# A change to a kernel

A Trainium2 kernel in raw Bass. Each change is traced through the code before it is run; then its result is given, and at the end why.

## The inputs

From the reference program:

~~~python
kernel_name = 'mk_seq_postln_d2_jaxref_r8_7caa44'
~~~

The reference program's inputs, by name, type and shape:

~~~text
L0_attn_x: float32 [4, 512, 128]
L0_attn_W_qkv: float32 [128, 384]
L0_attn_b_qkv: float32 [384]
L0_attn_W_out: float32 [128, 128]
L0_attn_b_out: float32 [128]
L0_ffn_w_gate: float32 [16, 128]
L0_ffn_w1_e: float32 [16, 64, 128]
L0_ffn_w3_e: float32 [16, 64, 128]
L0_ffn_w2_e: float32 [16, 128, 64]
L0_ffn_w1_s: float32 [128, 128]
L0_ffn_w3_s: float32 [128, 128]
L0_ffn_w2_s: float32 [128, 128]
L1_attn_Wq: float32 [128, 128]
L1_attn_bq: float32 [128]
L1_attn_Wk: float32 [128, 128]
L1_attn_bk: float32 [128]
L1_attn_Wv: float32 [128, 128]
L1_attn_bv: float32 [128]
L1_attn_Wo: float32 [128, 128]
L1_attn_bo: float32 [128]
L1_attn_random_matrix: float32 [8, 32]
L1_ffn_W: float32 [128, 128]
L1_ffn_b: float32 [128]
L1_ffn_R: float32 [8, 128]
L1_ffn_A: float32 [8, 16, 128]
L1_ffn_B: float32 [8, 128, 16]
~~~

## The kernel

This version passes the check below. Parts that the changes do not touch are left out, as marked.

~~~python
from contextlib import ExitStack
import numpy as np
import concourse.bass as bass
from concourse import mybir
P = 128
F32 = mybir.dt.float32
BF16 = mybir.dt.bfloat16
ALU = mybir.AluOpType
ACT = mybir.ActivationFunctionType
X = mybir.AxisListType.X
NB, T, D = 4, 512, 128
NT = T // P
H, DH = 16, 8
HG = 4
NG = H // HG
GROUPS = NB * NG
KROW = 96
AHEAD = 2 * HG * NT + 4
E0, F0, EP = 16, 64, 8
E1, R1 = 8, 16
M1 = 32
HW = HG * DH
KVW = HW + 1
LN_EPS = 1e-5
TWO_ONES = float(np.array([0x3F803F80], np.uint32).view(np.float32)[0])
EARLY = dict(w_kq=4 * D, b_rope=4, cos=T, sin=T, w_v=D, ident=P, bv_row=D)
LATE = dict(w_out=D, bout_row=D, wg=E0, w1=E0 * F0, w3=E0 * F0, w2=EP * D, w1s=D, w3s=D, w2s=D, reset16=NT * E0,
            wqT=D, wkT=D, wv1=D, wo1=D, rbd=H * M1, bq_rep=P, bk_rep=P, bv1_row=D, bo1_row=D, mask=HW,
            lr=E1, la=E1 * R1, lw=D, lb=D, lb_row=D, reset8=NT * E1)
def columns(widths):
    at, out = 0, {}
    for name, n in widths.items():
        out[name] = (at, at + n)
        at += n
    return out, at
EARLY_AT, EARLY_N = columns(EARLY)
LATE_AT, LATE_N = columns(LATE)
def program(nc, x_in, xT_in, early_in, late_in, sel_in, identb_in, stack_dram, out):
    with ExitStack() as ctx:
        def sb(name, shape, dt=F32):
            return ctx.enter_context(nc.sbuf_tensor(name, shape, dt))
        def sem(name):
            return ctx.enter_context(nc.semaphore(name))
# ... lines 44 to 55 left out
        QS = [sb(f"QS{i}", [P, H, T], BF16) for i in range(2)]
        KS = [sb(f"KS{i}", [P, H, T], BF16) for i in range(2)]
        VA = [sb(f"VA{i}", [P, NT, H, 32]) for i in range(2)]
        probs = sb("probs", [P, 2, HG, T])
        OU = sb("OU", [P, 2, NG, T])
        negmax = sb("negmax", [P, 4, HG * NT])
        maxrem = sb("maxrem", [P, 2, HG * NT])
        maxq = sb("maxq", [P, 2, 3, HG * NT], BF16)
        maxp = sb("maxp", [3 * HG * NT, 2, P], BF16)
        rden = sb("rden", [P, NT, H])
# ... lines 66 to 77 left out
        VK = sb("VK", [P, NT, NG, KVW])
        KVB = sb("KVB", [P, 2, NG, HW])
# ... lines 80 to 88 left out
        QF = A1.rearrange("p (i c t) -> p i c t", i=2, c=NT)
        KF = B1[:, 0:4 * T].rearrange("p (n f) -> p n f", n=NT)
# ... lines 91 to 97 left out
        psum = ctx.enter_context(nc.psum_tensor("psum", [P, 8, 512], F32))
        ps = [psum[:, i, :] for i in range(8)]
        x_ld, res_ld, rope_ld, table_ld, early_ld, late_ld, init_pool, init_dve = (
            sem(n) for n in ("x_ld", "res_ld", "rope_ld", "table_ld", "early_ld", "late_ld", "init_pool", "init_dve"))
        sm_full, sm_free, s_full, exp_done, pv_done, o_evac = (
            sem(n) for n in ("sm_full", "sm_free", "s_full", "exp_done", "pv_done", "o_evac"))
        ps_full = [sem(f"ps_full{i}") for i in range(8)]
        rot0_done, rot_done, v_done, maxq_done, maxp_done, identb_ld = (
            sem(n) for n in ("rot0_done", "rot_done", "v_done", "maxq_done", "maxp_done", "identb_ld"))
        split_done = [sem(f"split_done{i}") for i in range(2)]
        parts_st = [sem(f"parts_st{i}") for i in range(2)]
        qk_ld = [sem(f"qk_ld{i}") for i in range(2)]
        qk_first = sem("qk_first")
        maxrow_ld = [sem(f"maxrow_ld{i}") for i in range(2)]
        attn_done, attnT_done, resT_done, x2T_done, x3T_done = (
            sem(n) for n in ("attn_done", "attnT_done", "resT_done", "x2T_done", "x3T_done"))
        sum_done = [sem(f"sum_done{k}") for k in range(4)]
        stat_done = [sem(f"stat_done{k}") for k in range(4)]
        rstd_done = [sem(f"rstd_done{k}") for k in range(4)]
        res_done = [sem(f"res_done{k}") for k in range(4)]
        expneg_done, cparts_done, cT_done = (sem(n) for n in ("expneg_done", "cparts_done", "cT_done"))
        tanh_done, gated_done, prod_done, hid_done, down_done = (
            sem(n) for n in ("tanh_done", "gated_done", "prod_done", "hid_done", "down_done"))
        dve_chain, pool_chain = (sem(n) for n in ("dve_chain", "pool_chain"))
        wr_done, row_done, kb_done, ks_ld, expq_done, qf_done, expk_done, kf_done, vk_done, kvb_done = (
            sem(n) for n in ("wr_done", "row_done", "kb_done", "ks_ld", "expq_done", "qf_done", "expk_done",
                             "kf_done", "vk_done", "kvb_done"))
        sums_done = [sem(f"sums_done{i}") for i in range(2)]
        floor_done, lh_done, lsub_done, lexp_done, gh_done, ghT_done, stored = (
            sem(n) for n in ("floor_done", "lh_done", "lsub_done", "lexp_done", "gh_done", "ghT_done", "stored"))
        bias_done = [sem(f"bias_done{k}") for k in range(4)]
        MISC = 7
        HALVES = GROUPS * NT * 2
        PAIRS = EP + 1
        last = NB - 1
        ropes = [("rope", b, m) for b in range(2) for m in range(4)]
        slots = [[] for _ in range(HALVES)]
        for b in range(NB):
            w = 32 * b
            for g in range(4):
                if 4 * b + g + 1 < GROUPS:
                    slots[max(0, w + 8 * g - 2)].append(("maxq", 4 * b + g + 1, 0))
                    slots[w + 8 * g].append(("max", 4 * b + g + 1, 0))
            if b + 1 < NB:
                slots[w + 2].append(("stacks", b + 1, 0))
                slots[w + 13].append(("val", b + 1, 0))
            if b + 2 < NB:
                for m, at in enumerate((7, 10, 17, 19)):
                    slots[w + at].append(("rope", b + 2, m))
                slots[w + 16].append(("split", b + 2, 0))
                slots[w + 24].append(("split", b + 2, 1))
                slots[w + 20].append(("store", b + 2, 0))
                slots[w + 28].append(("store", b + 2, 1))
            if b:
                for i, at in enumerate((1, 3, 5, 9)):
                    slots[w + at].append(("heads", b - 1, i))
                for kind, at in (("attnT", 12), ("proj", 15), ("norm", 24), ("resT", 26)):
                    slots[w + at].append((kind, b - 1, 0))
        slots[8].append(("late", 0, 0))
        for at, kind, b in ((1, "gate", 0), (16, "combine", 0), (17, "gate", 1), (31, "combine", 1)):
            slots[32 * last + at].append((kind, b, 0))
        beside = [[] for _ in range(NB * PAIRS + 12)]
        for at, kind, b, i in ((0, "gate", 2, 0), (0, "heads", 3, 0), (1, "heads", 3, 1), (2, "heads", 3, 2), (3, "heads", 3, 3),
                               (4, "attnT", 3, 0), (5, "wR", 0, 0), (5, "proj", 3, 0), (6, "wR", 0, 1), (7, "kb", 0, 0),
                               (7, "norm", 3, 0), (8, "combine", 2, 0), (8, "kb", 0, 1), (9, "resT", 3, 0),
                               (13, "gate", 3, 0), (20, "combine", 3, 0)):
            beside[at].append((kind, b, i))
        a_round = (("K", 0, 0), ("AT", 1, 0), ("K", 0, 1), ("Y1", 1, 0), ("K", 0, 2), ("ghT", 2, 0), ("K", 0, 3),
                   ("V", 0, 0), ("norm2", 1, 0), ("Y2", 2, 0), ("Q", 0, 0), ("Q", 0, 1), ("x3T", 1, 0), ("Q", 0, 2),
                   ("norm3", 2, 0), ("lg", 1, 0), ("Q", 0, 3), ("KV", 0, 0), ("O", 0, 1), ("O", 0, 0), ("OT", 0, 1),
                   ("OT", 0, 0))
        round_at = (4, 4, 5, 5, 5, 6, 6, 7, 7, 7, 8, 8, 9, 9, 9, 10, 10, 11, 12, 12, 12, 12)
        for n in range(NB):
            w = PAIRS * (n + 1)
            for at, kind in ((0, "chunk"), (1, "norm1"), (3, "x2T")):
                beside[w + at].append((kind, n, 0))
            if n + 1 < NB:
                for (kind, back, c), at in zip(a_round, round_at):
                    if n >= back:
                        beside[w + at].append((kind, n - back, c))
        layer2 = [s for one in beside[NB * PAIRS:] for s in one]
        del beside[NB * PAIRS:]
# ... lines 180 to 182 left out
        uses = [[] for _ in range(8)]
        in_misc = ("rope", "val", "max", "heads", "attnT", "proj", "resT", "gate", "combine", "wR", "kb", "x2T")
        uses[MISC] = [s for one in [[("val", 0, 0), ("max", 0, 0)]] + slots for s in one if s[0] in in_misc]
        for s in ropes:
            uses[s[2]].append(s)
        for i in range(NB * PAIRS):
            uses[i % 2].append(("gate_e", i, 0))
            uses[2 + i % 2].append(("up_e", i, 0))
            if i % PAIRS < EP:
                uses[4].append(("comb_e", i, 0))
        for b in range(NB):
            uses[5].append(("y_e", b, 0))
        bank_for = {"K": 2, "Q": 0, "V": 4, "KV": 5, "O": 5, "OT": 5, "AT": 7, "Y1": 4, "x3T": 7, "lg": 5, "ghT": 7, "Y2": 6, "x2T": 7}
        swap = 0
        for one in beside + [layer2]:
            for kind, b, c in one:
# ... lines 199 to 205 left out
                else:
                    bank = bank_for[kind] + (c % 2 if kind in ("K", "Q", "O", "OT") else 0)
                uses[bank].append((kind, b, c))
                if kind == "lg":
                    uses[7].append(("lh", b, 0))
        turn = {u: (bank, n) for bank in range(8) for n, u in enumerate(uses[bank])}
        def read_out(u):
# ... lines 213 to 216 left out
            return {"rope": (rot_done, 4 * (b - 1) + c + 1) if b else (rot0_done, c + 1), "val": (v_done, b + 1),
                    "max": (maxp_done, b + 1),
                    "heads": (attn_done, NT * b + c + 1), "attnT": (attnT_done, b + 1), "proj": (sum_done[0], b + 1),
                    "resT": (resT_done, b + 1), "gate": (expneg_done, b + 1), "combine": (cT_done, b + 1),
# ... lines 221 to 228 left out
        def sm_bank(u):
            return ps[(4, 5, 0, 1, 2, 3)[u % 6] if u < HG * NT else 4 + u % 2]
        def bank_of(u):
            return ps[turn[u][0]]
        def wait_free(eng, u):
            bank, n = turn[u]
            if n:
                eng.wait_ge(*read_out(uses[bank][n - 1]))
        def wait_full(eng, u):
            bank, n = turn[u]
            eng.wait_ge(ps_full[bank], n + 1 - sum(v[0] == "y_e" for v in uses[bank][:n]))
        def fullness(u):
            return ps_full[turn[u][0]]
        def wide(stack, first, end):
            return stack[first:end, :, :].rearrange("p h t -> p (h t)").bitcast(F32)
        def load_stack(eng, b, i, h0, h1, done):
            eng.wait_ge(parts_st[i], 48 * (b + 1))
            eng.dma_start((KS, QS)[i][b % 2][0:9 * DH, h0:h1, :], stack_dram[b, i, :, h0:h1, :]).then_inc(done, 16)
        block = ctx.enter_context(nc.Block())
        @block.sync
        def _(sp):
# ... lines 250 to 254 left out
            def store_parts(b, i):
                for p in range(3):
                    sp.wait_ge(split_done[i], 3 * b + p + 1)
                    rows_ = stack_dram[b, i].rearrange("(x y d) h t -> x y d h t", x=3, y=3)
                    rows_ = rows_[p] if i == 0 else rows_[:, p]
                    sp.dma_start(rows_.rearrange("c d h t -> (d h) c t"),
                                 parts[:, i, p, :].unsqueeze(1).to_broadcast([P, 3, T])).then_inc(parts_st[i], 16)
            def load_max(G):
                sp.wait_ge(maxp_done, G + 1)
                g = G % NG
                dst = QS[(G // NG) % 2][KROW:KROW + 3, HG * g:HG * (g + 1), :]
                sp.dma_start(dst.rearrange("i h (q t) -> i (h q) t", q=NT), maxp[:, G % 2, :])\
                    .then_inc(maxrow_ld[G % 2], 16)
# ... lines 268 to 281 left out
            for w in range(HALVES):
                for kind, a, m in slots[w]:
                    if kind == "max":
                        load_max(a)
                    if kind == "store":
                        store_parts(a, m)
            sp.wait_ge(kb_done, 2)
            for i in range(3):
                sp.dma_start(bias_stack[i:i + 1, :, :], bias_parts[0:1, :, i, :]).then_inc(ks_ld, 16)
            for b in range(NB):
                sp.wait_ge(res_done[3], b + 1)
                sp.dma_start(out[b * T:(b + 1) * T, :].rearrange("(n p) d -> p n d", p=P),
                             outb[:, b * NT:(b + 1) * NT, :]).then_inc(stored, 16)
            sp.wait_ge(stored, 16 * NB)
        @block.gpsimd
        def _(pool):
            n = [0]
            def link(ins):
                n[0] += 1
                ins.then_inc(pool_chain, 1)
                pool.wait_ge(pool_chain, n[0])
            def tt(o, a, b, op):
                return nc.gpsimd.tensor_tensor(out=o, in0=a, in1=b, op=op)
            def rope_split(b, i):
                v = rot[:, 2 * i, :]
                pool.wait_ge(rot_done, 4 * (b - 1) + 2 * i + 2)
                pool.wait_ge(parts_st[i], 48 * b)
                link(tt(v, v, c_["cos"], ALU.mult))
                link(tt(rot[:, 2 * i + 1, :], rot[:, 2 * i + 1, :], c_["sin"], ALU.mult))
                link(tt(v, v, rot[:, 2 * i + 1, :], ALU.add))
                nc.gpsimd.tensor_scalar(parts[:, i, 0, :], v, 1.0, None, ALU.mult).then_inc(split_done[i], 1)
            def rest_split(b, i):
                v = rot[:, 2 * i, :]
                pool.wait_ge(split_done[i], 3 * b + 1)
                link(tt(v, v, parts[:, i, 0, :], ALU.subtract))
                nc.gpsimd.tensor_scalar(parts[:, i, 1, :], v, 1.0, None, ALU.mult).then_inc(split_done[i], 1)
                pool.wait_ge(split_done[i], 3 * b + 2)
                tt(parts[:, i, 2, :], v, parts[:, i, 1, :], ALU.subtract).then_inc(split_done[i], 1)
            def split_max(G):
                pool.wait_ge(sm_free, HG * NT * (G + 1))
                if G >= 2:
                    wait_full(pool, ("max", G - 2, 0))
                v, r, o = negmax[:, G % 4, :], maxrem[:, G % 2, :], maxq[:, G % 2, :, :]
                link(nc.gpsimd.tensor_scalar(o[:, 0, :], v, 1.0, None, ALU.mult))
                link(tt(r, v, o[:, 0, :], ALU.subtract))
                link(nc.gpsimd.tensor_scalar(o[:, 1, :], r, 1.0, None, ALU.mult))
                tt(o[:, 2, :], r, o[:, 1, :], ALU.subtract).then_inc(maxq_done, 1)
            def deviation(k, b):
                pool.wait_ge(stat_done[k], b + 1)
                link(nc.gpsimd.tensor_scalar(var[:, b, :], mv[:, b, :, 1], LN_EPS, None, ALU.add))
                tt(rstd[:, b, :], var[:, b, :], minus_half[:, :], ALU.pow).then_inc(rstd_done[k], 1)
            def add_row(name, k, b):
                v = res[:, b * NT:(b + 1) * NT, :]
                tt(v, v, c_[name].unsqueeze(1).to_broadcast([P, NT, D]), ALU.add).then_inc(bias_done[k], 1)
            def beside_pool(kind, a, m):
                if kind == "rope" and m % 2 == 1 and a:
                    rope_split(a, m // 2)
                if kind == "split":
                    rest_split(a, m)
                if kind == "maxq":
                    split_max(a)
                if kind == "norm":
                    deviation(0, a)
                if kind == "norm1":
                    deviation(1, a)
                if kind == "norm2":
                    deviation(2, a)
                if kind == "norm3":
                    deviation(3, a)
                if kind == "x2T":
                    pool.wait_ge(x2T_done, a + 1)
                    add_row("bo1_row", 2, a)
                if kind == "x3T":
                    pool.wait_ge(x3T_done, a + 1)
                    add_row("lb_row", 3, a)
            link(nc.gpsimd.memset(minus_half[:, :], -0.5))
            nc.gpsimd.memset(wide(KS[0], 64, KROW), 0.0).then_inc(init_pool, 1)
            pool.wait_ge(init_pool, 1)
            link(nc.gpsimd.memset(wide(QS[1], 64, KROW), 0.0))
            link(nc.gpsimd.memset(wide(KS[1], 64, KROW), 0.0))
            nc.gpsimd.memset(wide(KS[1], KROW, P), TWO_ONES).then_inc(init_pool, 1)
            pool.wait_ge(init_pool, 2)
            pool.wait_ge(table_ld, 16)
            beside_pool("rope", 1, 1)
            beside_pool("split", 1, 0)
            for i in range(2):
                link(nc.gpsimd.memset(VA[i][:, :, :, DH + 1:], 0.0))
                nc.gpsimd.memset(VA[i][:, :, :, DH:DH + 1], 1.0).then_inc(init_pool, 1)
                pool.wait_ge(init_pool, i + 3)
            beside_pool("rope", 1, 3)
            beside_pool("split", 1, 1)
            link(nc.gpsimd.memset(onesb[:, :], 1.0))
            nc.gpsimd.memset(VK[:, :, :, :], 1.0).then_inc(init_pool, 1)
            pool.wait_ge(init_pool, 5)
            for w in range(HALVES):
                for s in slots[w]:
                    beside_pool(*s)
                if w == 7:
                    pool.wait_ge(res_ld, 16)
                    pool.wait_ge(late_ld, 32)
                if w % 32 == 7:
                    add_row("bout_row", 0, w // 32)
# ... lines 384 to 387 left out
        def _(pe):
            mm = nc.tensor.matmul
            tr = nc.tensor.transpose
            def scores_for_max(u):
                G, i = divmod(u, HG * NT)
                b, h, qt = G // NG, HG * (G % NG) + i // NT, i % NT
                if i == 0 and G == 0:
                    pe.wait_ge(qk_first, 32)
                if i == 0 and (G == 1 or G and G % NG == 0):
                    pe.wait_ge(qk_ld[b % 2], 32 * (b // 2 + 1))
                if G == 0 and u >= 6:
                    pe.wait_ge(sm_free, u - 5)
                if G:
                    pe.wait_ge(sm_free, u - 3 if u < HG * NT + 2 else u - 1)
                mm(sm_bank(u)[:, :], QS[b % 2][0:KROW, h, qt * P:(qt + 1) * P], KS[b % 2][0:KROW, h, :],
                   start=True, stop=True).then_inc(sm_full, 1)
            def scores(w):
# ... lines 405 to 407 left out
                if w == 0:
                    pe.wait_ge(init_dve, 3)
                    pe.wait_ge(sm_free, HG * NT)
                if kt == 0 and hf == 0:
                    pe.wait_ge(maxrow_ld[G % 2], 16 * (G // 2 + 1))
                if w >= 2:
# ... lines 414 to 419 left out
            def values(n, half):
# ... lines 421 to 423 left out
                if half == 0:
                    pe.wait_ge(exp_done, 2 * n + 2)
                    if n % (NG * NT) == 0:
                        pe.wait_ge(v_done, b + 1)
                        pe.wait_ge(init_pool, 4)
                    if kt == 0 and G:
                        pe.wait_ge(o_evac, G)
                for j in range(HG):
                    h = HG * (G % NG) + j
                    last_ = mm(ps[6][32 * j:32 * j + 32, q], VA[b % 2][:, kt, h, :], probs[:, n % 2, j, q],
                               start=(kt == 0 and half == 0), stop=(kt == NT - 1), tile_position=(0, 32 * j),
                               skip_group_check=True)
                if half:
                    last_.then_inc(pv_done, 1)
            def base_layer(b):
                for t in range(NT):
                    n = b * T + t * P
                    mm(bank_of(("Y2", b, 0))[:, t * P:(t + 1) * P], xT[:, n:n + P], c_["lw"], start=(t == 0), stop=False,
                       skip_group_check=True)
            def beside_pe(kind, b, m):
                if kind in ("norm", "norm1", "norm2", "norm3", "chunk", "stacks", "split", "store", "late", "maxq"):
                    return
                u = (kind, b, m)
                o = bank_of(u)
                def tile_of(t):
                    return xT[:, b * T + t * P:b * T + (t + 1) * P]
                def cols(t, n_=P):
                    return o[:, t * n_:(t + 1) * n_]
                if kind == "heads" and m == 0:
                    pe.wait_ge(o_evac, NG * (b + 1))
                if kind == "attnT":
# ... lines 455 to 467 left out
                if kind == "combine":
                    pe.wait_ge(cparts_done, b + 1)
                if kind == "K" and m == 0:
                    pe.wait_ge(x2T_done, b + 1)
                    pe.wait_ge(wr_done, 2)
# ... lines 473 to 476 left out
                if kind == "OT":
                    pe.wait_ge(sums_done[m], b + 1)
                if kind == "O" and m == 1:
                    pe.wait_ge(kvb_done, b + 1)
                    pe.wait_ge(qf_done, 4 * (b + 1))
# ... lines 482 to 488 left out
                if kind == "rope":
                    if b and m == 0:
                        pe.wait_ge(x_ld, 16 * min(b, 2))
                    last_ = mm(o[:, :], c_["w_kq"][:, m * D:(m + 1) * D], xT[:, b * T:(b + 1) * T], start=True, stop=True)
                if kind == "val":
                    if b == 2:
                        pe.wait_ge(x_ld, 32)
                    for t in range(NT):
                        last_ = mm(cols(t), tile_of(t), c_["w_v"], start=True, stop=True)
                if kind == "max":
                    pe.wait_ge(maxq_done, b + 1)
                    if b == 0:
                        pe.wait_ge(identb_ld, 16)
                    last_ = mm(o[0:3 * HG * NT, 0:P], maxq[:, b % 2, :, :].rearrange("p i k -> p (i k)"), identb[:, :],
                               start=True, stop=True)
                if kind == "heads":
# ... lines 505 to 582 left out
            for u in range(HG * NT + 1):
                scores_for_max(u)
            beside_pe("max", 0, 0)
            for u in range(HG * NT + 1, AHEAD):
                scores_for_max(u)
                if u in (AHEAD - 10, AHEAD - 9, AHEAD - 6):
                    scores((AHEAD - 10, AHEAD - 9, AHEAD - 6).index(u))
            for n in range(HALVES // 2):
                def ahead(i):
                    u = AHEAD + 4 * n + i
                    if u < GROUPS * HG * NT:
                        scores_for_max(u)
# ... lines 595 to 598 left out
                ahead(1)
                for s in slots[2 * n]:
                    beside_pe(*s)
                values(n, 1)
# ... lines 603 to 608 left out
            def down(i):
                b, p = divmod(i, PAIRS)
                pe.wait_ge(hid_done, i + 1)
                u = ("y_e", b, 0)
                if p == 0:
                    wait_free(pe, u)
                w2 = c_["w2s"] if p == EP else c_["w2"][:, p * D:(p + 1) * D]
                for t in range(NT):
                    last_ = mm(bank_of(u)[:, t * D:(t + 1) * D], hid[:, i % 3, t * P:(t + 1) * P], w2,
                               start=(p == 0 and t == 0), stop=(p == EP and t == NT - 1), skip_group_check=True)
                last_.then_inc(down_done, 1)
            pe.wait_ge(exp_done, HALVES)
            pe.wait_ge(sm_free, GROUPS * HG * NT)
            for i in range(NB * PAIRS):
                b, p = divmod(i, PAIRS)
# ... lines 624 to 644 left out
        def _(act):
            fn = nc.scalar.activation
            def exps(w):
                n, hf = divmod(w, 2)
                act.wait_ge(s_full, w + 1)
                if n >= 2:
                    act.wait_ge(pv_done, n - 1)
                fn(probs[:, n % 2, 2 * hf:2 * hf + 2, :], psum[:, 2 * hf:2 * hf + 2, :], ACT.Exp,
                   scale=float(DH) ** -0.5).then_inc(exp_done, 1)
            def outputs(G):
                b = G // NG
                act.wait_ge(pv_done, NT * (G + 1))
                if b >= 2 and G % NG == 0:
                    wait_full(act, ("heads", b - 2, 3))
                fn(OU[:, b % 2, G % NG, :], ps[6][:, :], ACT.Copy).then_inc(o_evac, 1)
            def beside_act(kind, a, m):
                u = (kind, a, m)
                if kind == "late":
                    act.dma_start(late[:, :], late_in).then_inc(late_ld, 16)
                    act.dma_start(sel[:, :, :], sel_in).then_inc(late_ld, 16)
                if kind == "max":
                    wait_full(act, u)
                    if a >= 2:
                        act.wait_ge(maxrow_ld[a % 2], 16 * (a // 2))
                    fn(maxp[:, a % 2, :], bank_of(u)[0:3 * HG * NT, 0:P], ACT.Copy).then_inc(maxp_done, 1)
                if kind == "stacks":
# ... lines 671 to 674 left out
                    for i in range(2):
                        load_stack(act, a, i, 0, H, qk_ld[a % 2])
                if kind == "rope" and a:
                    wait_full(act, u)
                    act.wait_ge(split_done[m // 2], 3 * a)
# ... lines 680 to 685 left out
                if kind in ("attnT", "AT"):
                    wait_full(act, u)
                    if kind == "AT" and a:
                        wait_full(act, ("Y1", a - 1, 0))
                    if kind == "AT" and not a:
                        wait_full(act, ("proj", last, 0))
                    if kind == "attnT" and a:
                        wait_full(act, ("proj", a - 1, 0))
                    fn(attnT[:, :], bank_of(u)[:, :], ACT.Copy).then_inc(attnT_done, 1)
# ... lines 695 to 737 left out
            for s in ropes[4:]:
                beside_act(*s)
            beside_act("max", 0, 0)
            for w in range(3):
                exps(w)
            for n in range(HALVES // 2):
                if 2 * n + 3 < HALVES:
                    exps(2 * n + 3)
                if n % NT == NT - 1:
                    outputs(n // NT)
                for s in slots[2 * n]:
                    beside_act(*s)
                if 2 * n + 4 < HALVES:
                    exps(2 * n + 4)
                for s in slots[2 * n + 1]:
                    beside_act(*s)
            for i in range(NB * PAIRS):
# ... lines 755 to 764 left out
        def _(dve):
            V = nc.vector
            n = [0]
            def link(ins):
                n[0] += 1
                ins.then_inc(dve_chain, 1)
                dve.wait_ge(dve_chain, n[0])
            def after(ins):
                n[0] += 1
                at = n[0]
                ins.then_inc(dve_chain, 1)
                yield
                dve.wait_ge(dve_chain, at)
            urgent, routing = [], []
            def step(count):
                for _ in range(count):
                    while urgent or routing:
                        chain = urgent or routing
                        if next(chain[0], "end") != "end":
                            break
                        chain.pop(0)
            def finish(everything=False):
                while urgent or everything and routing:
                    step(1)
            def tt(o, a, b, op):
                return V.tensor_tensor(out=o, in0=a, in1=b, op=op)
            def r3(k, e, tile=rt):
                return tile[:, k, 0:NT * e].rearrange("p (t e) -> p t e", e=e)
            def z_of(k, b):
                return z[:, 2 if k == 1 else b % 2, :, :]
            def add_residual(k, b, y):
                dve.wait_ge(*((res_done[0] if k == 1 else bias_done[k]), b + 1))
                if k == 0 and b >= 2:
                    dve.wait_ge(res_done[0], b - 1)
                if k == 1 and b:
                    dve.wait_ge(res_done[1], b)
                if k == 2:
                    dve.wait_ge(*((res_done[3], b - 1) if b >= 2 else (res_done[0], b + 3)))
                if k == 3:
                    dve.wait_ge(res_done[2], b + 1)
                tt(z_of(k, b), y.rearrange("p (t d) -> p t d", d=D), res[:, b * NT:(b + 1) * NT, :], ALU.add)\
                    .then_inc(sum_done[k], 1)
            stats_used = []
            def statistics(k, b):
                dve.wait_ge(sum_done[k], b + 1)
                if stats_used:
                    dve.wait_ge(*stats_used[-1])
                stats_used.append((stat_done[k], b + 1))
                for t in range(NT):
                    ins = V.bn_stats(stats[:, t, :], z_of(k, b)[:, t, :])
# ... lines 815 to 821 left out
            def normalise(k, b):
                dve.wait_ge(rstd_done[k], b + 1)
                target = outb if k == 3 else res
                for t in range(NT):
                    ins = V.tensor_scalar(target[:, b * NT + t, :], z_of(k, b)[:, t, :], mv[:, b, t, 0:1],
                                          rstd[:, b, t:t + 1], ALU.subtract, ALU.mult)
                    if t == NT - 1:
                        ins.then_inc(res_done[k], 1)
                    yield
            def top(tile, vals, m8, k, e, at, reset):
                thr = m8[:, :, k - 1:k].to_broadcast([P, NT, e])
                gt, eq, inc, le = (r3(at + i, e, tile) for i in range(4))
                cnt = tile[:, at + 4, 0:NT]
                tt(eq, vals, thr, ALU.is_equal)
                yield from after(tt(gt, vals, thr, ALU.is_gt))
                V.tensor_tensor_scan(tile[:, at + 2, 0:NT * e], c_[reset], tile[:, at + 1, 0:NT * e], 0.0, ALU.mult, ALU.add)
                yield from after(V.reduce_sum(cnt, gt, X))
                yield from after(V.tensor_scalar(cnt, cnt, -1.0, float(k), ALU.mult, ALU.add))
                yield from after(tt(le, inc, cnt.unsqueeze(2).to_broadcast([P, NT, e]), ALU.is_le))
                yield from after(tt(eq, eq, le, ALU.mult))
                yield from after(tt(gt, gt, eq, ALU.add))
            def route(a):
                dve.wait_ge(expneg_done, a + 1)
                s = r3(1, E0)
                yield from after(V.tensor_scalar(rt[:, 0, :], rt[:, 0, :], 1.0, None, ALU.add))
                yield from after(V.reciprocal(rt[:, 1, :], rt[:, 0, :]))
                sg = rt[:, 1, :].rearrange("p (g e) -> p g e", e=4)
# ... lines 849 to 854 left out
                yield from after(V.tensor_reduce(out=gs[:, :, 0:4], in_=pr.rearrange("p (t g) e -> p t g e", g=4), axis=X,
                                                 op=ALU.max))
                m8 = r3(5, 8)
                for t in range(NT):
                    ins = V.max(m8[:, t, :], gs[:, t, :])
                yield from after(ins)
                yield from top(rt, gs, m8, 2, 8, 6, "reset8")
                allow = r3(6, 8)[:, :, 0:4]
                am1 = r3(11, 4)
                V.tensor_scalar(am1, allow, -1.0, None, ALU.add)
                mk = rt[:, 12, :].rearrange("p (t g e) -> p t g e", g=4, e=4)
                s44 = rt[:, 1, :].rearrange("p (t g e) -> p t g e", g=4, e=4)
                yield from after(tt(mk, s44, allow.unsqueeze(3).to_broadcast([P, NT, 4, 4]), ALU.mult))
                yield from after(tt(mk, mk, am1.unsqueeze(3).to_broadcast([P, NT, 4, 4]), ALU.add))
                masked = r3(12, E0)
                for t in range(NT):
                    ins = V.max(m8[:, t, :], masked[:, t, :])
                yield from after(ins)
                yield from top(rt, masked, m8, 4, E0, 13, "reset16")
                w = r3(18, E0)
                yield from after(tt(w, s, r3(13, E0), ALU.mult))
                tot = rt[:, 19, 0:NT]
                yield from after(V.reduce_sum(tot, w, X))
                yield from after(V.tensor_scalar(tot, tot, 1e-6, None, ALU.add))
                yield from after(V.reciprocal(tot, tot))
                yield from after(tt(w, w, tot.unsqueeze(2).to_broadcast([P, NT, E0]), ALU.mult))
                if a:
                    wait_full(dve, ("combine", a - 1, 0))
                yield from after(V.tensor_copy(cparts[:, :, 0:E0], w))
                yield from after(tt(w, w, cparts[:, :, 0:E0], ALU.subtract))
                yield from after(V.tensor_copy(cparts[:, :, E0:2 * E0], w))
                tt(cparts[:, :, 2 * E0:], w, cparts[:, :, E0:2 * E0], ALU.subtract).then_inc(cparts_done, 1)
                yield
            def lora_gates(b):
# ... lines 889 to 891 left out
                yield from after(V.reduce_sum(tot, e, X))
                yield from after(V.reciprocal(tot, tot))
                yield from after(tt(gate8[:, :, :], e, tot.unsqueeze(2).to_broadcast([P, NT, E1]), ALU.mult))
                m8 = r3(5, 8, rl)
                for t in range(NT):
                    ins = V.max(m8[:, t, :], gate8[:, t, :])
                yield from after(ins)
                yield from top(rl, gate8[:, :, :], m8, 2, E1, 6, "reset8")
                yield from after(tt(gate8[:, :, :], gate8[:, :, :], r3(6, E1, rl), ALU.mult))
                yield from after(V.reduce_sum(tot, gate8[:, :, :], X))
                yield from after(V.tensor_scalar(tot, tot, 1e-6, None, ALU.add))
                yield from after(V.reciprocal(tot, tot))
                yield from after(tt(gate8[:, :, :], gate8[:, :, :], tot.unsqueeze(2).to_broadcast([P, NT, E1]), ALU.mult))
                dve.wait_ge(lh_done, b + 1)
                v = gh.rearrange("p n (e r) -> p n e r", r=R1)
                tt(v, v, gate8[:, :, :].unsqueeze(3).to_broadcast([P, NT, E1, R1]), ALU.mult).then_inc(gh_done, 1)
                yield
            def reduce_scores(u):
                G, i = divmod(u, HG * NT)
                dve.wait_ge(sm_full, u + 1)
                if i == 0 and G >= 4:
                    dve.wait_ge(maxq_done, G - 3)
                V.tensor_reduce(out=negmax[:, G % 4, i:i + 1], in_=sm_bank(u)[:, :], axis=X, op=ALU.max,
                                negate=True).then_inc(sm_free, 1)
            def split_max(G):
                dve.wait_ge(sm_free, HG * NT * (G + 1))
                if G >= 2:
                    wait_full(dve, ("max", G - 2, 0))
                v, r, o = negmax[:, G % 4, :], maxrem[:, G % 2, :], maxq[:, G % 2, :, :]
                yield from after(V.tensor_copy(o[:, 0, :], v))
                yield from after(tt(r, v, o[:, 0, :], ALU.subtract))
                yield from after(V.tensor_copy(o[:, 1, :], r))
                tt(o[:, 2, :], r, o[:, 1, :], ALU.subtract).then_inc(maxq_done, 1)
                yield
            def beside_dve(kind, a, m):
                u = (kind, a, m)
                if kind == "maxq" and a == 0:
                    urgent.insert(0, split_max(a))
                if kind == "rope" and a == 0:
                    wait_full(dve, u)
                    if m == 0:
                        dve.wait_ge(table_ld, 16)
                    V.scalar_tensor_tensor(out=rot[:, m, :], in0=bank_of(u)[:, :], scalar=c_["b_rope"][:, m:m + 1],
                                           in1=c_["cos"] if m % 2 == 0 else c_["sin"],
                                           op0=ALU.add, op1=ALU.mult).then_inc(rot0_done, 1)
                    if m % 2:
                        dve.wait_ge(rot0_done, m + 1)
                        i = m // 2
                        v = rot[:, m - 1, :]
                        link(tt(v, v, rot[:, m, :], ALU.add))
                        V.tensor_copy(parts[:, i, 0, :], v).then_inc(split_done[i], 1)
                        dve.wait_ge(split_done[i], 1)
                        link(tt(v, v, parts[:, i, 0, :], ALU.subtract))
                        V.tensor_copy(parts[:, i, 1, :], v).then_inc(split_done[i], 1)
                        dve.wait_ge(split_done[i], 2)
                        tt(parts[:, i, 2, :], v, parts[:, i, 1, :], ALU.subtract).then_inc(split_done[i], 1)
                if kind == "val":
                    wait_full(dve, u)
                    if a >= 2:
                        dve.wait_ge(pv_done, NG * NT * (a - 1))
                    tt(VA[a % 2][:, :, :, 0:DH], bank_of(u)[:, :].rearrange("p (t h d) -> p t h d", t=NT, d=DH),
                       c_["bv_row"].rearrange("p (h d) -> p h d", d=DH).unsqueeze(1).to_broadcast([P, NT, H, DH]),
                       ALU.add).then_inc(v_done, 1)
                if kind == "heads":
                    wait_full(dve, u)
                    if a >= 2 and m == 0:
                        wait_full(dve, ("attnT", a - 2, 0))
                    v = bank_of(u)[:, :].rearrange("p (h c) -> p h c", c=32)
                    link(V.reciprocal(rden[:, m, :], v[:, :, DH]))
                    tt(attn[:, a % 2, m, :].rearrange("p (h d) -> p h d", d=DH), v[:, :, 0:DH],
                       rden[:, m, :].unsqueeze(2).to_broadcast([P, H, DH]), ALU.mult).then_inc(attn_done, 1)
                if kind in ("proj", "Y1", "Y2"):
                    wait_full(dve, u)
                    k = {"proj": 0, "Y1": 2, "Y2": 3}[kind]
                    add_residual(k, a, bank_of(u)[:, :])
                    urgent.append(statistics(k, a))
                if kind == "chunk":
                    dve.wait_ge(down_done, (a + 1) * PAIRS)
                    add_residual(1, a, bank_of(("y_e", a, 0))[:, :])
                    urgent.append(statistics(1, a))
                if kind in ("norm", "norm1", "norm2", "norm3", "resT", "x2T", "x3T", "combine", "ghT"):
                    finish(kind in ("combine", "ghT"))
                if kind[:4] == "norm":
                    urgent.append(normalise(int(kind[4:] or 0), a))
                if kind == "gate":
                    routing.append(route(a))
                if kind == "kb":
                    wait_full(dve, u)
                    if m:
                        dve.wait_ge(kb_done, m)
                    V.tensor_scalar(bias_row[:, :], bank_of(u)[:, :], 1.0, None, ALU.add).then_inc(row_done, 1)
                    dve.wait_ge(row_done, m + 1)
                    v, o = bias_row[0:1, :], bias_parts[0:1, m, :, :]
                    link(V.tensor_copy(o[:, 0, :], v))
                    link(tt(v, v, o[:, 0, :], ALU.subtract))
                    link(V.tensor_copy(o[:, 1, :], v))
                    tt(o[:, 2, :], v, o[:, 1, :], ALU.subtract).then_inc(kb_done, 1)
                if kind == "K":
                    i = 4 * a + m
                    dve.wait_ge(expk_done, i + 1)
                    if a and m == 0:
                        wait_full(dve, ("KV", a - 1, 0))
                    V.scalar_tensor_tensor(out=KF[:, m, :], in0=ek_[:, i % 2, :], scalar=1.0, in1=bank_of(u)[:, :],
                                           op0=ALU.min, op1=ALU.max).then_inc(kf_done, 1)
                    step(3)
                if kind == "V":
# ... lines 998 to 1004 left out
                if kind == "Q":
                    i = 4 * a + m
                    dve.wait_ge(expq_done, i + 1)
                    if a >= 2 and m == 0:
                        wait_full(dve, ("O", a - 2, 0))
                    V.scalar_tensor_tensor(out=QF[:, a % 2, m, :], in0=eq_[:, i % 2, :], scalar=1.0, in1=bank_of(u)[:, :],
                                           op0=ALU.min, op1=ALU.max).then_inc(qf_done, 1)
                    step(3)
                if kind == "KV":
# ... lines 1014 to 1016 left out
                    kv = bank_of(u)[:, 0:NG * KVW].rearrange("p (c k) -> p c k", k=KVW)
                    own = c_["mask"].unsqueeze(1).to_broadcast([P, NG, HW])
                    tt(KVB[:, 1, :, :], own, kv[:, :, HW:KVW].to_broadcast([P, NG, HW]), ALU.mult)
                    tt(KVB[:, 0, :, :], kv[:, :, 0:HW], own, ALU.mult).then_inc(kvb_done, 1)
                    step(8)
                if kind == "OT" and m == 1:
                    wait_full(dve, u)
                    V.tensor_scalar(rt[:, 20, :], bank_of(u)[:, 0:NT * H], 256e-6, None, ALU.max).then_inc(floor_done, 1)
                    step(1)
                    dve.wait_ge(floor_done, a + 1)
                    link(V.reciprocal(rt[:, 21, :], rt[:, 20, :]))
                if kind == "OT" and m == 0:
                    wait_full(dve, u)
                    if a >= 2:
                        wait_full(dve, ("AT", a - 2, 0))
                    tt(attn[:, a % 2, :, :].rearrange("p t (h d) -> p t h d", d=DH),
                       bank_of(u)[:, :].rearrange("p (t h d) -> p t h d", t=NT, d=DH),
                       rt[:, 21, :].rearrange("p (t h) -> p t h", h=H).unsqueeze(3).to_broadcast([P, NT, H, DH]),
                       ALU.mult).then_inc(attn_done, 1)
                    step(8)
                if kind == "lg":
                    wait_full(dve, u)
                    lg = bank_of(u)[:, 0:NT * E1].rearrange("p (t e) -> p t e", e=E1)
                    mx = rl[:, 2, 0:NT]
                    link(V.tensor_reduce(out=mx, in_=lg, axis=X, op=ALU.max))
                    tt(r3(0, E1, rl), lg, mx.unsqueeze(2).to_broadcast([P, NT, E1]), ALU.subtract).then_inc(lsub_done, 1)
                    routing.append(lora_gates(a))
            V.memset(minus1[:, :], -1.0).then_inc(init_dve, 1)
            V.memset(wide(QS[0], 64, KROW), 0.0).then_inc(init_dve, 1)
            for s in ropes[:4]:
                beside_dve(*s)
            dve.wait_ge(early_ld, 16)
            beside_dve("val", 0, 0)
            V.memset(wide(KS[0], KROW, P), TWO_ONES).then_inc(init_dve, 1)
            for u in range(AHEAD):
                reduce_scores(u)
                if u == HG * NT:
                    beside_dve("maxq", 0, 0)
                    finish()
            for w in range(HALVES):
                for i in range(2):
                    if AHEAD + 2 * w + i < GROUPS * HG * NT:
                        reduce_scores(AHEAD + 2 * w + i)
                    step(2)
                for s in slots[w]:
                    beside_dve(*s)
            for i in range(NB * PAIRS):
                b, p = divmod(i, PAIRS)
                g, u = ("gate_e", i, 0), ("up_e", i, 0)
                dve.wait_ge(tanh_done, i + 1)
                h_ = gate_s[:, i % 2, :]
                V.scalar_tensor_tensor(out=h_, in0=h_, scalar=1.0, in1=bank_of(g)[:, :], op0=ALU.add, op1=ALU.mult)\
                    .then_inc(gated_done, 1)
                step(1)
                wait_full(dve, u)
                dve.wait_ge(gated_done, i + 1)
                if i >= 3:
                    dve.wait_ge(down_done, i - 2)
                if p == EP:
                    V.scalar_tensor_tensor(out=hid[:, i % 3, :], in0=h_, scalar=0.5, in1=bank_of(u)[:, :],
                                           op0=ALU.mult, op1=ALU.mult).then_inc(hid_done, 1)
                else:
                    tt(prod[:, i % 2, :], h_, bank_of(u)[:, :], ALU.mult).then_inc(prod_done, 1)
                    step(2)
                    dve.wait_ge(prod_done, b * EP + p + 1)
                    c = ("comb_e", i, 0)
                    wait_full(dve, c)
                    tt(hid[:, i % 3, :], prod[:, i % 2, :], bank_of(c)[:, :], ALU.mult).then_inc(hid_done, 1)
                step(3)
                for s in beside[i]:
                    beside_dve(*s)
            for s in layer2:
                beside_dve(*s)
            finish()
def rows(v):
    return np.broadcast_to(np.asarray(v)[None, :], (P, v.shape[0]))
def kernel(**inputs):
    import concourse.bacc as bacc
# ... lines 1095 to 1105 left out
    inv = (1.0 / np.float32(10000.0) ** (np.arange(0, DH, 2, dtype=np.float32) / np.float32(DH))).astype(np.float32)
    ang = (np.arange(T, dtype=np.float32)[None, :] * inv[d % (DH // 2)][:, None]).astype(np.float64)
    sign = np.where(d < DH // 2, -1.0, 1.0)[:, None]
    early = dict(w_kq=np.concatenate([wk[:, order], wk[:, partner], wq[:, order], wq[:, partner]], 1), w_v=wv,
                 b_rope=np.stack([b_k[order], b_k[partner], b_q[order], b_q[partner]], 1),
# ... lines 1111 to 1119 left out
    def reset(e):
        v = np.ones((P, NT, e), np.float32)
        v[:, :, 0] = 0.0
        return v.reshape(P, NT * e)
    w2 = a["L0_ffn_w2_e"].transpose(0, 2, 1).reshape(EP, 2 * F0, D).transpose(1, 0, 2).reshape(P, EP * D)
    late = dict(w_out=a["L0_attn_W_out"], bout_row=rows(a["L0_attn_b_out"]), wg=a["L0_ffn_w_gate"].T,
                w1=a["L0_ffn_w1_e"].reshape(E0 * F0, D).T, w3=a["L0_ffn_w3_e"].reshape(E0 * F0, D).T, w2=w2,
                w1s=a["L0_ffn_w1_s"].T, w3s=a["L0_ffn_w3_s"].T, w2s=a["L0_ffn_w2_s"].T, reset16=reset(E0),
                wqT=a["L1_attn_Wq"].T, wkT=a["L1_attn_Wk"].T, wv1=a["L1_attn_Wv"], wo1=a["L1_attn_Wo"], rbd=rbd,
                bq_rep=np.broadcast_to(a["L1_attn_bq"][:, None], (D, P)), bk_rep=np.broadcast_to(a["L1_attn_bk"][:, None], (D, P)),
                bv1_row=rows(a["L1_attn_bv"]), bo1_row=rows(a["L1_attn_bo"]), mask=mask,
                lr=a["L1_ffn_R"].T, la=a["L1_ffn_A"].reshape(E1 * R1, D).T, lw=a["L1_ffn_W"].T,
# ... lines 1132 to 1143 left out
    args = [nc.dram_tensor(k, v.shape, mybir.dt.from_np(v.dtype), kind="ExternalInput").ap() for k, v in arrays.items()]
    stack_dram = nc.dram_tensor("stack_dram", (NB, 2, 9 * DH, H, T), BF16, kind="Internal").ap()
    out = nc.dram_tensor("out_y", (NB * T, D), F32, kind="ExternalOutput").ap()
# ... lines 1147 to 1150 left out
~~~

## The check

Each version is built for the chip and then run in the instruction-level simulator with its race detector on. The run must end, and the outputs must be finite and agree with the reference within bounds. A version can fail by a data race, a semaphore race, a deadlock, NaN or inf, wrong values, a read of memory that it has not written, or a refusal by the build. The simulator fills memory that was never written with NaN and refuses most reads of bytes that still belong to an earlier tile.

## Change 1, to the kernel above

~~~diff
--- before.py
+++ after.py
@@ -317,15 +317,6 @@
                 nc.gpsimd.tensor_scalar(parts[:, i, 1, :], v, 1.0, None, ALU.mult).then_inc(split_done[i], 1)
                 pool.wait_ge(split_done[i], 3 * b + 2)
                 tt(parts[:, i, 2, :], v, parts[:, i, 1, :], ALU.subtract).then_inc(split_done[i], 1)
-            def split_max(G):
-                pool.wait_ge(sm_free, HG * NT * (G + 1))
-                if G >= 2:
-                    wait_full(pool, ("max", G - 2, 0))
-                v, r, o = negmax[:, G % 4, :], maxrem[:, G % 2, :], maxq[:, G % 2, :, :]
-                link(nc.gpsimd.tensor_scalar(o[:, 0, :], v, 1.0, None, ALU.mult))
-                link(tt(r, v, o[:, 0, :], ALU.subtract))
-                link(nc.gpsimd.tensor_scalar(o[:, 1, :], r, 1.0, None, ALU.mult))
-                tt(o[:, 2, :], r, o[:, 1, :], ALU.subtract).then_inc(maxq_done, 1)
             def deviation(k, b):
                 pool.wait_ge(stat_done[k], b + 1)
                 link(nc.gpsimd.tensor_scalar(var[:, b, :], mv[:, b, :, 1], LN_EPS, None, ALU.add))
@@ -338,8 +329,6 @@
                     rope_split(a, m // 2)
                 if kind == "split":
                     rest_split(a, m)
-                if kind == "maxq":
-                    split_max(a)
                 if kind == "norm":
                     deviation(0, a)
                 if kind == "norm1":
@@ -925,7 +914,7 @@
                 yield
             def beside_dve(kind, a, m):
                 u = (kind, a, m)
-                if kind == "maxq" and a == 0:
+                if kind == "maxq":
                     urgent.insert(0, split_max(a))
                 if kind == "rope" and a == 0:
                     wait_full(dve, u)
@@ -1050,7 +1039,7 @@
             V.memset(wide(KS[0], KROW, P), TWO_ONES).then_inc(init_dve, 1)
             for u in range(AHEAD):
                 reduce_scores(u)
-                if u == HG * NT:
+                if u == HG * NT - 1:
                     beside_dve("maxq", 0, 0)
                     finish()
             for w in range(HALVES):
~~~

### Trace

1. Hunks, in order.
- Hunk 1 removes `split_max` from the gpsimd block. It touched `negmax`, `maxrem`, `maxq`, waits on `sm_free` and on `ps_full[7]` through `wait_full(pool, ("max", G - 2, 0))`, and the `maxq_done` increment.
- Hunk 2 removes its call from `beside_pool`.
- Hunk 3 makes `beside_dve` do `urgent.insert(0, split_max(a))` for every group, G = 0 to 15, where before only G = 0 did.
- Hunk 4 moves the group 0 split in the vector prelude from after `reduce_scores(16)` to after `reduce_scores(15)`.

2. Removed pool work. The waits that leave with it are `sm_free >= 16*(G+1)`, the `max` fullness wait and the `pool_chain` links. Does other pool work lean on them? `rope_split` waits on `rot_done` and `parts_st`, `rest_split` on `split_done`, `deviation` on `stat_done[k]`, `add_row` on `res_ld` and `late_ld` or on `x2T_done` and `x3T_done`. The counter `n[0]` in `link` is counted while the code is emitted, so fewer links stay consistent. Each remaining piece has its own waits.

3. Hunk 4. After `reduce_scores(15)`, `sm_free` reaches 16 and `split_max(0)` waits for `HG * NT * 1` = 16. These are the vector engine's own earlier increments, so the wait can be met. `finish()` drains the four operations, and the last gives `maxq_done` = 1. PE issues u = 0 to 16, where u = 16 needs `sm_free >= 13`, then `max` 0 waits for `maxq_done >= 1`. This is met without `reduce_scores(16)`. The earlier position closes.

4. Operands and buffers of the vector split. `V.tensor_copy(o[:, 0, :], v)` writes bf16 in SBUF from fp32 in SBUF, and the `tt` inputs `negmax` and `maxq` both start at partition 0, so neither the quadrant rule nor PSUM access is at stake. Each read of a result made inside the split follows a `dve_chain` wait from `after`, which is what the Trainium skill's VectorE page asks for in a same-engine read-after-write. For G >= 2 the fullness wait covers PE's read of `maxq[G % 2]`. PE itself waited on `maxq_done`, so the last read of `maxrem[G % 2]` is covered too. `negmax[G % 4]` is overwritten only after `maxq_done >= G - 3`. No data race appears.

5. Timing of the new splits. `insert` only queues a generator. It emits instructions only in a later `step` or `finish`. Is each emitted before someone needs it?
- `split_max(G)` is queued at slot max(0, 8G - 10), and PE's `max` G stands at slot 8(G - 1).
- Middle trip, G = 5: queued at slot 30, where 38 + 60 = 98 reductions are done against 96 needed. At w = 31 two `step(2)` calls emit all four operations. PE needs it at slot 32, so there is room.
- Last, G = 15: queued at 110, PE at 112. There is room again.
- G = 1: max(0, 0 - 2) = 0, so `("maxq", 1, 0)` and `("max", 1, 0)` both sit in `slots[0]`. The margin of two slots is gone here.

6. G = 1 on the vector engine. The prelude reduces u = 0 to 35 (`AHEAD` = 2*4*4 + 4 = 36). Main loop, w = 0: `reduce_scores(36)`, `step(2)` with `urgent` and `routing` empty, `reduce_scores(37)`, `step(2)` again empty. Then `for s in slots[w]` reaches `maxq` 1 and queues the generator. The `max` entry has no action in the printed vector code, and the kinds that call `finish` are the norm kinds, `resT`, `x2T`, `x3T`, `combine` and `ghT`, none of them in slot 0. So no instruction of `split_max(1)` has been emitted.
Next, w = 1, i = 0: `reduce_scores(38)` comes first and holds `dve.wait_ge(sm_full, 39)`. Only afterwards does `step(2)` emit `split_max(1)`. On the vector queue the split stands behind the wait for score 38.

7. G = 1 on PE. For n = 0, `ahead(i)` issues u = 36 + i. The printed order is `ahead(1)`, then `for s in slots[2 * n]: beside_pe(*s)`, then `values(n, 1)`. PE has therefore issued up to u = 37 when it meets `("max", 1, 0)`, whose line is `pe.wait_ge(maxq_done, b + 1)` = 2. Could u = 38 come earlier, in the omitted lines between the `ahead` definition and `ahead(1)`? Scores are matched to reductions by a running `sm_full` count and alternate banks, so 38 must follow 37, and 37 is issued by `ahead(1)`. Between `ahead(1)` and the slot loop nothing is left out. Score 38 is behind the `maxq_done` wait.

8. Closing the loop. PE waits for `maxq_done >= 2`, whose only remaining source of the second increment is `split_max(1)` on the vector queue. The vector queue waits for `sm_full >= 39`, whose source is `scores_for_max(38)` on PE behind that wait. Neither count can be supplied by another engine: `sm_full` comes only from `scores_for_max`, and the pool split was removed. Before the change gpsimd ran `split_max(1)` at its own slot 0, needing only `sm_free >= 32`, which the prelude supplies. So that independent queue broke what is now a cycle. The Trainium skill's page on debugging hangs names unsatisfiable semaphore waits as a usual kernel-level cause.

9. Remaining place: preemption of `statistics` by the front insert. Waits in `after` carry their own `at` value and `pop(0)` removes the finished split, so the paused chain resumes unharmed.

10. Weighing. Buffers, dtypes and the earlier group 0 split close. The cycle at slot 0 is certain on every schedule, because both sides are in-order queues, and it is met soon after the prelude, before any output. The forecast is a deadlock between PE and the vector engine over `maxq_done` and `sm_full`.

Verdict before the run: it deadlocks (chance of passing: 4 in 100).

### Result

The version deadlocked.

~~~text
DeadlockException: Deadlock detected!
simulate(): machine quiescent with 54 timeline(s) still parked — deadlock:
  core 0 I-220: parked on SemWait { wait: SyncWait { sync_type: semaphore, id: 105, ant_name: Some("late_ld"), wait_mode: sem_ge_imm, wait_value: Some(32), wait_reg: None }, receive_overhead_ns: 35 }
  core 0 I-3119: parked on SemWait { wait: SyncWait { sync_type: semaphore, id: 121, ant_name: Some("ps_full7"), wait_mode: sem_ge_imm, wait_value: Some(3), wait_reg: None }, receive_overhead_ns: 8 }
  core 0 I-4055: parked on SemWait { wait: SyncWait { sync_type: semaphore, id: 108, ant_name: Some("sm_full"), wait_mode: sem_ge_imm, wait_value: Some(39), wait_reg: None }, receive_overhead_ns: 7 }
[cut]
~~~

## Trying a fix

Steps 6 to 8 found it: `sm_full` 39 is the vector wait in `reduce_scores(38)`, `ps_full7` 3 is ACT's for `max` 1, and `late_ld` 32 is gpsimd's at `w == 7`. Group 1 has no later slot before PE needs it, so its split must be emitted where it is queued.

~~~diff
--- before.py
+++ after.py
@@ -917,4 +917,6 @@
                 if kind == "maxq":
                     urgent.insert(0, split_max(a))
+                    if a == 1:
+                        finish()
                 if kind == "rope" and a == 0:
                     wait_full(dve, u)
~~~

`finish()` emits all four operations of `split_max(1)` after `reduce_scores(37)` and before the wait for 39. It needs `sm_free` at 32, while 38 reductions are done, so `maxq_done` reaches 2 and PE goes on. Groups 2 to 15 each keep two slots, and the two `step(2)` calls of the second supply the four steps. The remaining risk is a semaphore race or a wait in left-out lines, hidden so far by the early stop; it weighs little. Chance of passing: 90 in 100.

The patched version passed the check.

The patched version passed, so the split for group 1 emitted inside slot 0 breaks the cycle in the simulator; it was not run on a chip. The patch cures the fault and keeps all splits on the vector engine. It gives up only the interleaving of that one split with reductions: `urgent` is empty before it, so `finish()` drains nothing else. The try's "must be emitted where it is queued" is too strict: moving `("max", 1, 0)` to slot 2 could be another mend, since the steps at w = 1 would then come before it.

## Why change 1 failed

The rule, from the code: an in-order queue cannot supply an increment placed behind its own wait, when that wait needs the consumer of the increment to go on. `slots[max(0, w + 8 * g - 2)]` clamps the entry for group 1 into the slot of its consumer. Before the change, gpsimd issued that split from a queue of its own, needing only `sm_free` 32 of the prelude's 36. A chip would hang too (not run).

The trace in hindsight. The forecast was right. Steps 5 to 8 decided it and hold. Step 7 passed left-out lines before `ahead(1)` and argued that score 38 could not be there; the parked wait for 39 bears this out. The patched version settles steps 3, 4 and 9 for the simulator: the earlier group 0 split, the vector operands and the front insert all stand in it.

To carry over. When work moves from a queue of its own to a generator that another engine drains later, check the first, clamped slot: find where its instructions are really emitted against that engine's next wait and against the consumer's wait in the same slot.
